# A change to a kernel

A Trainium2 kernel in Tile for eight cores. Each change is traced through the code before it is run; then its result is given, and at the end why.

## The inputs

From the reference program:

~~~python
kernel_name = 'mk_conv_attn_hybrid_d2_conv_nhwc768_r2_c5be90'
~~~

The reference program's inputs, by name, type and shape, before any split over the cores:

~~~text
x: bfloat16 [4, 32, 32, 384]
L0_conv_in_proj_w: bfloat16 [384, 384]
L0_conv_conv_w: bfloat16 [192, 1, 3, 3]
L0_conv_conv_b: bfloat16 [192]
L0_conv_x_proj_w: bfloat16 [4, 56, 192]
L0_conv_dt_projs_w: bfloat16 [4, 192, 24]
L0_conv_dt_projs_b: bfloat16 [4, 192]
L0_conv_A_logs: bfloat16 [768, 16]
L0_conv_Ds: bfloat16 [768]
L0_conv_out_norm_g: bfloat16 [192]
L0_conv_out_norm_b: bfloat16 [192]
L0_conv_out_proj_w: bfloat16 [384, 192]
L1_attn_w_qkv: bfloat16 [384, 1152]
L1_attn_b_qkv: bfloat16 [1152]
L1_attn_w_proj: bfloat16 [384, 384]
L1_attn_b_proj: bfloat16 [384]
L1_ffn_router_w: bfloat16 [384, 8]
L1_ffn_w1: bfloat16 [8, 384, 1536]
L1_ffn_b1: bfloat16 [8, 1536]
L1_ffn_w2: bfloat16 [8, 1536, 384]
L1_ffn_b2: bfloat16 [8, 384]
~~~

## The kernel

This version passes the check below. Parts that the changes do not touch are left out, as marked.

~~~python
import numpy as np
import ml_dtypes
import concourse.bass as bass
from concourse import mybir
from concourse.replica_groups import get_cc_xor_peer_info
BF = mybir.dt.bfloat16
F32 = mybir.dt.float32
F16 = mybir.dt.float16
U32 = mybir.dt.uint32
I32 = mybir.dt.int32
ALU = mybir.AluOpType
ACT = mybir.ActivationFunctionType
ENG = mybir.EngineType
PSUM = bass.MemoryType.PSUM
DRAM = bass.MemoryType.DRAM
ALL = [list(range(8))]
def input_shard_spec():
    c8 = ("core_a", "core_b", "hbm")
    return {
        "x": (("core_a", "core_b"), None, None, None),
        "L1_ffn_w1": (c8, None, None),
        "L1_ffn_b1": (c8, None),
        "L1_ffn_w2": (c8, None, None),
        "L1_ffn_b2": (c8, None),
    }
def _bf_consts():
    e = np.eye(128, dtype=np.float32)
    s2 = np.zeros((128, 128), np.float32)
    s2[:64, :64] = np.eye(64)
    s2[64:, :64] = np.eye(64)
    i = np.arange(128)
    ust = (i[:, None] < i[None, :]).astype(np.float32)
    ones = np.ones((128, 128), np.float32)
    bd = np.kron(np.eye(4), np.ones((32, 32))).astype(np.float32) / np.sqrt(np.float32(32.0))
    g = np.arange(384) // 12
    m2 = np.zeros((128, 384), np.float32)
    m2[:32] = g[None, :] == np.arange(32)[:, None]
    return (np.concatenate([e, m2], 1).astype(ml_dtypes.bfloat16),
            np.concatenate([s2, ust, ones, bd], 1).astype(ml_dtypes.bfloat16))
def _half_consts():
    t = np.zeros((128, 96), np.float32)
    t[:, 0:32] = np.arange(32)
    j = np.arange(32)
    t[:, 32:64] = 4 * np.arange(128)[:, None] + 512 * (j // 4) + j % 4 - 2048
    t[:32, 64:96] = np.eye(32)
    return t.astype(np.float16)
def _core_table():
    t = np.zeros((8, 128, 112), np.float32)
    g = np.arange(384) // 12
    m = (g[:, None] == np.arange(32)[None, :]).astype(np.float32) / 12.0
    m = m.reshape(3, 128, 32).transpose(1, 0, 2).reshape(128, 96)
    for r in range(8):
        t[r, :, 0] = r % 2
        t[r, :, 1] = 1 - r % 2
        t[r, :, 16:112] = m
    return t
def kernel(tc, ins, outs):
    nc = tc.nc
    pe, ve, se, gp, sy = nc.tensor, nc.vector, nc.scalar, nc.gpsimd, nc.sync
# ... lines 60 to 69 left out
    with (
        tc.tile_pool(name="const", bufs=1) as cp,
        tc.tile_pool(name="dram", bufs=1, space=DRAM) as dp,
    ):
        cbf = cp.tile([128, 512], BF, name="cbf")
        cb2 = cp.tile([128, 512], BF, name="cb2")
        ctab = cp.tile([128, 112], F32, name="ctab")
        iot = cp.tile([128, 96], F16, name="iot")
        tokv = iot[:, 32:64]
        idh = iot[0:32, 64:96]
        ident = cbf[:, 0:128]
# ... lines 81 to 84 left out
        phalf = cp.tile([128, 8], F32, name="phalf")
        ve.memset(phalf[:], -0.5)
        def rstd_of(out_ap, var_ap, eps, pool, n):
            p = var_ap.shape[0]
            v = pool.tile([128, n], F32, name="rs_v", tag="rs_v", bufs=2)
            ve.tensor_scalar(v[0:p], var_ap, eps, None, ALU.add)
            gp.tensor_tensor(out_ap, v[0:p], phalf[0:p, 0:n], ALU.pow)
        gsz = cp.tile([128, 4, 192], BF, name="gsz")
        woT = cp.tile([128, 2, 384], BF, name="woT")
        xres = cp.tile([128, 4, 384], BF, name="xres")
        yf0 = cp.tile([128, 1024], BF, name="yf0")
        yf1 = cp.tile([64, 512], BF, name="yf1")
        yp1 = cp.tile([64, 512], BF, name="yp1")
        yin0 = cp.tile([128, 512], BF, name="yin0")
        yin1 = cp.tile([64, 512], BF, name="yin1")
        vkp = cp.tile([128, 384], BF, name="vkp")
        ohall = cp.tile([128, 8, 32], BF, name="ohall")
        xall = nc.dram_tensor("xall", [8, 128, 1536], BF)
        eall = nc.dram_tensor("eall", [8, 4, 128, 384], BF)
        peer = {}
        def open_peer():
            cm = tc.collective(replica_groups=ALL, shared_outs=[yin0[:], yin1[:], vkp[:], ohall[:], xall[:, :, :]], sems=5)
            peer["cm"], peer["cc"], peer["n"] = cm, cm.__enter__(), 0
        def to_peer(dst, src_of):
            cc = peer["cc"]
            sem = cc.sems[peer["n"]]
            peer["n"] += 1
            for arm in tc.SwitchCoreId([ENG.Pool], n=512):
                pi = get_cc_xor_peer_info(arm.logical, 1, node_id_4=arm.node_id_4)
                cc.remote_dma(dst, src_of(arm.logical % 2), remote_sem=sem, pid=pi.peer_pid,
                              routing_id=pi.peer_routing_id, dma_engine_mask=pi.peer_dma_mask)
                cc.wait_inc(sem, bin(pi.peer_dma_mask).count("1"), acquire=[dst])
        with (
            tc.tile_pool(name="scan", bufs=1) as sp,
        ):
            wpool = tc.tile_pool(name="psW", bufs=1, space=PSUM)
            tpool = tc.tile_pool(name="psT", bufs=1, space=PSUM)
            ypool = tc.tile_pool(name="psY", bufs=2, space=PSUM)
            ppool = tc.tile_pool(name="psP", bufs=4, space=PSUM)
# ... lines 124 to 127 left out
            def pst(shape, dt, tag="t"):
                return psum[tag].tile(shape, dt, name="ps_" + tag, tag=tag)
            y0 = [pst([128, 512], F32, "y") for _ in range(2)]
            y1 = pst([128, 512], F32, "w")
            xs0 = sp.tile([128, 1024], BF, name="xs0")
            xs1 = sp.tile([128, 1024], BF, name="xs1")
            dd = sp.tile([128, 3, 1024], F32, name="dd")
            duT = sp.tile([128, 3, 8, 128], BF, name="duT")
            bcT = sp.tile([128, 64, 8], BF, name="bcT")
            cTf = sp.tile([128, 32, 8], F32, name="cTf")
            Aa = sp.tile([128, 3, 16], F32, name="Aa")
            dg0 = sp.tile([128, 128], BF, name="dg0")
            dg1 = sp.tile([64, 192], BF, name="dg1")
            c_dr = dp.tile([64, 1024], BF, name="c_dr")
            nm2 = sp.tile([128, 3, 2], BF, name="nm2")
            winT = sp.tile([128, 3, 384], BF, name="winT")
            du = sp.tile([128, 3, 1024], BF, name="du")
            brow = sp.tile([1, 192], BF, name="brow")
            pre = tc.tile_pool(name="pre", bufs=1, side="right")
            pp = pre.__enter__()
            se.preload_act_table(ACT.Exp)
            warm = pp.tile([128, 512], BF, name="warm")
            ve.memset(warm[:], 0.0)
            xt = pp.tile([128, 8, 384], BF, name="xt")
# ... lines 152 to 160 left out
            w_in = pp.tile([128, 3, 384], BF, name="w_in")
# ... lines 162 to 164 left out
            cw = pp.tile([128, 2, 9], BF, name="cw")
            cwd = ins["L0_conv_conv_w"].rearrange("c o a b -> c (o a b)")
            cvb = pp.tile([128, 2], BF, name="cvb")
            cbd = ins["L0_conv_conv_b"].rearrange("(c o) -> c o", o=1)
            xpw = pp.tile([56, 2, 192], BF, name="xpw")
            dtw = pp.tile([128, 2, 2, 24], BF, name="dtw")
# ... lines 171 to 175 left out
            alog = pp.tile([128, 3, 16], BF, name="alog")
            dtb = pp.tile([128, 3], BF, name="dtb")
            dsk = pp.tile([128, 2, 2], BF, name="dsk")
            def one(ap):
                return ap.rearrange("e c n -> (e c) n")
            def oneac(ap):
                return ap.rearrange("e c a n -> (e c) a n")
# ... lines 183 to 201 left out
            msc.__enter__()
            def filler(n):
                for _ in range(n):
                    pe.matmul(y0[0][:], warm[:, 0:128], warm[:], start=True, stop=True)
            filler(14)
            xh0 = pp.tile([128, 34, 34], BF, name="xh0")
            xh1 = pp.tile([128, 34, 34], BF, name="xh1")
            wd = pp.tile([128, 2, 2, 256], BF, name="wd")
            ae = pp.tile([128, 3, 16], F32, name="ae")
            cwf = pp.tile([128, 2, 9], F32, name="cwf")
            cwt = pp.tile([128, 2, 9], F32, name="cwt")
            gp.memset(xh0[:], 0.0)
            gp.memset(xh1[:], 0.0)
            gp.memset(wd[:, :, :, 128:256], 0.0)
            gp.memset(wd[64:128, :, 1, 0:128], 0.0)
            gp.tensor_scalar(cwf[:], cw[:], ctab[:, 1:2], 1.0, ALU.mult, ALU.mult)
            for t in range(2):
                gp.tensor_scalar(cwt[:, t].rearrange("p (a b) -> p a b", a=3),
                                 cw[:, t].rearrange("p (a b) -> p b a", a=3), ctab[:, 0:1], 1.0, ALU.mult, ALU.mult)
            gp.tensor_tensor(cwf[:], cwf[:], cwt[:], ALU.add)
            cdg = pp.tile([128, 9, 128], BF, name="cdg")
            cd1 = pp.tile([128, 6, 2, 64], BF, name="cd1")
            gp.affine_select(cdg[:], cwf[:, 0].unsqueeze(2).broadcast_to([128, 9, 128]), [[0, 9], [-1, 128]],
                             ALU.is_equal, 0.0, base=0, channel_multiplier=1)
            xT = pp.tile([128, 3, 1024], BF, name="xT")
            st = pp.tile([128, 3, 2, 6], F32, name="st")
            mv = pp.tile([128, 3, 2], F32, name="mv")
            for k in range(3):
                ps = pst([128, 8, 128], BF, "p")
                for q in range(8):
                    pe.transpose(ps[:, q], xt[:, q, 128 * k:128 * k + 128], ident)
                se.copy(xT[:, k], ps[:].rearrange("p a b -> p (a b)"))
                for i in range(2):
                    ve.bn_stats(st[:, k, i], xT[:, k, 512 * i:512 * i + 512])
                ve.bn_aggr(mv[:, k], st[:, k].rearrange("p a b -> p (a b)"))
            gp.tensor_scalar(ae[:], alog[:], 78.0, None, ALU.min)
            wraw = pp.tile([128, 3, 384], BF, name="wraw")
            for k in range(3):
                ps = pst([128, 3, 128], BF, "p" if k else "t")
                for o in range(3):
                    pe.transpose(ps[:, o], w_in[:, o, 128 * k:128 * k + 128], ident)
                se.copy(wraw[:, k], ps[:].rearrange("p a b -> p (a b)"))
            xpT = pp.tile([128, 2, 64], BF, name="xpT")
            gp.memset(xpT[64:128, 1], 0.0)
            dtT = pp.tile([24, 2, 192], BF, name="dtT")
            for a in range(2):
                ps = pst([128, 4, 128], BF, "t" if a else "p")
                for ct in range(2):
                    n = 128 - 64 * ct
                    pe.transpose(ps[0:n, ct, 0:56], xpw[:, a, 128 * ct:128 * ct + n], ident[0:56, 0:56])
                    pe.transpose(ps[0:24, 2 + ct, 0:n], dtw[0:n, a, ct], ident[0:n, 0:n])
                se.copy(dtT[:, a], ps[0:24, 2:4].rearrange("p a b -> p (a b)")[:, 0:192])
                for ct in range(2):
                    n = 128 - 64 * ct
                    se.copy(xpT[0:n, ct].rearrange("p (k a n) -> p k a n", k=2, a=2)[:, :, a],
                            ps[0:n, ct, 24:56].rearrange("p (k n) -> p k n", k=2))
            filler(8)
            m2 = pp.tile([128, 3, 1], F32, name="m2")
            ve.tensor_tensor(m2[:], mv[:, :, 0:1], mv[:, :, 0:1], ALU.mult)
            ve.tensor_tensor(mv[:, :, 1:2], mv[:, :, 1:2], m2[:], ALU.add)
# ... lines 262 to 264 left out
            gm = pp.tile([32, 2], F32, name="gm")
            ve.tensor_copy(gm[:], gps[:])
            gv = pp.tile([32, 1], F32, name="gv")
            ve.scalar_tensor_tensor(gv[:], gm[:, 0:1], gm[:, 0:1], gm[:, 1:2], ALU.mult, ALU.subtract)
            ve.tensor_scalar(gv[:], gv[:], -1.0, 1e-5, ALU.mult, ALU.add)
            grs = pp.tile([32, 1], F32, name="grs")
            gp.tensor_tensor(grs[:], gv[:], phalf[0:32, 0:1], ALU.pow)
            gr4 = pp.tile([32, 4], BF, name="gr4")
            ve.tensor_scalar(gr4[:, 2:3], gm[:, 0:1], -1.0, None, ALU.mult)
            ve.scalar_tensor_tensor(gr4[:, 3:4], gm[:, 0:1], -1.0, gr4[:, 2:3], ALU.mult, ALU.subtract)
            ve.tensor_copy(gr4[:, 0:1], grs[:])
            ve.tensor_tensor(gr4[:, 1:2], grs[:], gr4[:, 0:1], ALU.subtract)
            for a in range(2):
                for kt in range(2):
                    n = 128 - 64 * kt
                    ps = pst([128, 192], F32, "p")
                    pe.matmul(ps[0:n], xpw[0:24, a, 128 * kt:128 * kt + n], dtT[:, a], start=True, stop=True)
                    se.copy(wd[0:n, a, kt, 0:128], ps[0:n, 0:128])
                    se.copy(wd[0:n, a, kt, 128 + 64 * a:192 + 64 * a], ps[0:n, 128:192])
            se.activation(ae[:], ae[:], ACT.Exp)
            se.activation(Aa[:], ae[:], ACT.Copy, scale=-1.0)
            se.preload_act_table(ACT.Silu)
            filler(2)
            cps = pst([128, 3, 4], F32, "p")
            for k in range(3):
                pe.matmul(cps[:, k], cbf[0:32, 128 + 128 * k:256 + 128 * k], gr4[:], start=True, stop=True)
            filler(4)
            crs = pp.tile([128, 3], F32, name="crs")
            ve.tensor_copy(nm2[:], cps[:, :, 2:4])
# ... lines 294 to 297 left out
            wc1 = pp.tile([128, 3, 2, 64], BF, name="wc1")
            gp.tensor_copy(wc1[:], winT[:, :, 128:192].unsqueeze(2).broadcast_to([128, 3, 2, 64]))
            gp.memset(cd1[64:128, 3:6], 0.0)
            w6 = cwf[0:64, 1].rearrange("p (a b) -> p a b", a=3)[:, 0::2]
            for i in range(2):
                gp.affine_select(cd1[0:64, 3 * i:3 * i + 3], w6[:, i].unsqueeze(2).unsqueeze(3).broadcast_to([64, 3, 2, 64]),
                                 [[0, 3], [0, 2], [-1, 64]], ALU.is_equal, 0.0, base=0, channel_multiplier=1)
            gp.affine_select(cd1[64:128, 0:3], cwf[64:128, 1, 3:6].unsqueeze(2).unsqueeze(3).broadcast_to([64, 3, 2, 64]),
                             [[0, 3], [0, 2], [-1, 64]], ALU.is_equal, 0.0, base=0, channel_multiplier=1)
            cvf = pp.tile([128, 2], F32, name="cvf")
            gp.tensor_copy(cvf[:], cvb[:])
            dtf = sp.tile([128, 3], F32, name="dtf")
            gp.tensor_copy(dtf[:], dtb[:])
            dsf = pp.tile([128, 2], F32, name="dsf")
# ... lines 312 to 318 left out
            def lw(ct, k):
                return winT[:, k, 0:128] if ct == 0 else wc1[:, k].rearrange("p a b -> p (a b)")
# ... lines 321 to 324 left out
            bcol = pp.tile([128, 2], F32, name="bcol")
            ve.tensor_copy(bcol[:], bps[:, :, 0])
            ve.tensor_tensor(bcol[:], bcol[:], bps[:, :, 1], ALU.add)
            for ct in range(2):
                for hf in range(2):
# ... lines 330 to 335 left out
                    else:
                        dsts = [(0, 64, xh1[0:64, 1 + 16 * hf:17 + 16 * hf, 1:33]),
                                (64, 128, xh1[64:128, 16 * hf:16 + 16 * hf, 1:33])]
                    for lo, hi, dst in dsts:
                        if hf == 0:
                            ve.tensor_scalar(dst, src[lo:hi], bcol[lo:hi, ct:ct + 1], None, ALU.add)
                        else:
                            se.activation(dst, src[lo:hi], ACT.Identity, bias=bcol[lo:hi, ct:ct + 1])
            for ct, xs in enumerate((xs0, xs1)):
                for hf in range(2):
                    pu = pst([128, 512], F32, "p")
                    o = pu[:].rearrange("p (a b) -> p a b", a=16)
                    if ct == 0:
                        for t in range(9):
                            di, dj = t // 3, t % 3
                            pe.matmul(o, cdg[:, t], xh0[:, 16 * hf + di:16 * hf + di + 16, dj:dj + 32], start=(t == 0), stop=(t == 8))
                    else:
                        for dj in range(3):
                            pe.matmul(o, cd1[:, dj].rearrange("p a b -> p (a b)"), xh1[:, 16 * hf:16 * hf + 16, dj:dj + 32], start=(dj == 0), stop=False)
                        for dj in range(3):
                            pe.matmul(o, cd1[:, 3 + dj].rearrange("p a b -> p (a b)"), xh1[:, 16 * hf + 2:16 * hf + 18, dj:dj + 32], start=False, stop=(dj == 2))
                    se.activation(xs[:, 512 * hf:512 * hf + 512], pu[:], ACT.Silu, bias=cvf[:, ct:ct + 1])
            def dts_mm(T, hf):
                pu = y0[hf][:] if T == 2 else (y1[:] if hf == 0 else y0[0][:]) if T == 1 else pst([128, 512], F32, "p")[:]
                dirs = (0, 1) if T == 1 else (T // 2,)
                cs = 128 if T == 1 else 0
                nmm = 2 * len(dirs)
                i = 0
                for a in dirs:
                    for kt, xs in enumerate((xs0, xs1)):
                        if T != 1 or a == 0:
                            rhs = xs[:, 512 * hf:512 * hf + 512]
                        else:
                            lo = 1023 - 512 * hf
                            rhs = xs[:, lo:lo - 512:-1] if hf == 0 else xs[:, 511::-1]
                        pe.matmul(pu, wd[:, a, kt, cs:cs + 128], rhs, start=(i == 0), stop=(i == nmm - 1))
                        i += 1
                return [pu]
            def dts_sp(T, pus):
                for hf in range(2):
                    se.activation(dd[:, T, 512 * hf:512 * hf + 512], pus[hf], ACT.Softplus, bias=dtf[:, T:T + 1])
            def dus(T):
                if T == 0:
                    for hf in range(2):
                        sl = slice(512 * hf, 512 * hf + 512)
                        ve.tensor_tensor(du[:, T, sl], dd[:, T, sl], xs0[:, sl], ALU.mult)
                else:
                    gp.tensor_tensor(du[:, T], dd[:, T], xs0[:], ALU.mult)
            def duts(T):
                if T == 0:
                    for hf in range(2):
                        ps = pst([128, 4, 128], BF, "p")
                        for j in range(4):
                            pe.transpose(ps[:, j], du[:, T, 512 * hf + 128 * j:512 * hf + 128 * j + 128], ident)
                        ve.tensor_copy(duT[:, T, 4 * hf:4 * hf + 4], ps[:])
                else:
                    ps = pst([128, 8, 128], BF)
                    for j in range(8):
                        pe.transpose(ps[:, j], du[:, T, 128 * j:128 * j + 128], ident)
                    se.copy(duT[:, T], ps[:])
            csb = pp.tile([64, 2, 1024], BF, name="csb")
            def bc_rows(hf):
                sl = slice(512 * hf, 512 * hf + 512)
                pc = pst([64, 512], F32, "p")
                for kt, xs in enumerate((xs0, xs1)):
                    pe.matmul(pc[:], xpT[:, kt], xs[:, sl], start=(kt == 0), stop=(kt == 1))
                ve.tensor_copy(csb[:, 0, sl], pc[:])
            dt0 = dts_mm(0, 0)
            bc_rows(0)
# ... lines 405 to 407 left out
            pt_ = pst([128, 8, 64], BF, "p")
            for j in range(8):
                pe.transpose(pt_[:, j], csb[:, 0, 128 * j:128 * j + 128], ident[0:64, 0:64])
            dus(0)
            ve.tensor_copy(bcT[:].rearrange("p n j -> p j n"), pt_[:])
            sy.dma_start(out=c_dr[0:32], in_=csb[32:64, 0])
            duts(0)
            d2 = dts_mm(2, 0) + dts_mm(2, 1)
            ve.tensor_copy(cTf[:].rearrange("p n j -> p j n"), pt_[:, :, 32:64])
            def csb_rev():
                gp.tensor_copy(csb[32:64, 1], csb[32:64, 0, ::-1])
                sy.dma_start(out=c_dr[32:64], in_=csb[32:64, 1])
            ppool.__exit__(None, None, None)
            upool = tc.tile_pool(name="psU", bufs=2, space=PSUM)
            psum["u"] = upool.__enter__()
            W = {}
            def load_late():
                pre.__exit__(None, None, None)
                wlp = tc.tile_pool(name="late", bufs=1, side="right")
                W["pool"] = wlp
                wl = wlp.__enter__()
                W["bsz"] = wl.tile([128, 4, 256], BF, name="bsz")
                W["bszT"] = wl.tile([128, 4, 2, 128], BF, name="bszT")
                gp.memset(W["bsz"][:, :, 192:256], 0.0)
                gp.memset(woT[64:128, 1], 0.0)
                W["base"] = wl.tile([128, 4, 384], F32, name="base")
                W["xrT"] = wl.tile([128, 3, 4, 128], BF, name="xrT")
                W["w_out"] = w_out = wl.tile([128, 3, 192], BF, name="w_out")
                W["gb"] = gb = wl.tile([128, 2, 192], BF, name="gb")
# ... lines 437 to 439 left out
                W["w_qkv"] = w_qkv = wl.tile([128, 3, 1152], BF, name="w_qkv")
                W["b_qkv"] = b_qkv = wl.tile([128, 1152], BF, name="b_qkv")
                W["bpc"] = bpc = wl.tile([128, 3], BF, name="bpc")
                W["wrc"] = wl.tile([128, 3, 16], BF, name="wrc")
                W["wrf"] = wl.tile([128, 3, 8], F32, name="wrf")
                W["prs"] = wl.tile([128, 4, 16], F32, name="prs")
                W["wprT"] = wl.tile([128, 3, 3, 128], BF, name="wprT")
                W["bq"] = bq = wl.tile([128, 3], BF, name="bq")
                W["w_pr"] = w_pr = wl.tile([128, 3, 392], BF, name="w_pr")
                W["b_pr"] = b_pr = wl.tile([128, 392], BF, name="b_pr")
                gp.memset(b_qkv[:], 0.0)
                gp.memset(b_pr[:], 0.0)
                W["w_rt"] = w_rt = wl.tile([128, 3, 8], BF, name="w_rt")
                W["b_1"] = b_1 = wl.tile([128, 12], BF, name="b_1")
                W["b_2"] = b_2 = wl.tile([128, 384], BF, name="b_2")
# ... lines 455 to 465 left out
            with (
                tc.tile_pool(name="dbp", bufs=1) as dbp,
                tc.tile_pool(name="wk", bufs=3) as wk,
                tc.tile_pool(name="cbp", bufs=3) as cbp,
            ):
# ... lines 471 to 478 left out
                def diag(what, a, n):
                    t = dbp.tile([128, 8, 128], BF, name=f"d{what}{a}", bufs=7)
                    dgs[what, a, n] = t
                    col = 32 * (what == "C") + 16 * a + n
                    gp.affine_select(t[:], bcT[:, col].unsqueeze(2).broadcast_to([128, 8, 128]),
                                     [[0, 8], [-1, 128]], ALU.is_equal, 0.0, base=0, channel_multiplier=1)
                def load_c(i):
                    T, n = units[i]
                    if kinds[i] in "PV":
                        cb = cbp.tile([128, 1024], BF, name="cb")
                        cbs[i] = cb
                        for a in range(2):
                            row = (48 * a if T == 1 else 8 * T) + n
                            sy.dma_start(out=cb[64 * a:64 * a + 64], in_=c_dr[row:row + 1].broadcast_to([64, 1024]))
                def exps(i):
                    T, n = units[i]
                    dA = wk.tile([128, 1024], F32, name="dA", bufs=4)
                    dAs[i] = dA
                    se.activation(dA[:], dd[:, T], ACT.Exp, scale=Aa[:, T, n:n + 1])
                def mk_u(i):
                    T, n = units[i]
                    u = pst([128, 1024], F32, "u")
                    us[i] = u
                    for j in range(8):
                        sl = slice(128 * j, 128 * j + 128)
                        if T == 1:
                            pe.matmul(u[0:64, sl], duT[:, 1, j, 0:64], dgs["B", 0, n][:, j], start=True, stop=True)
                            pe.matmul(u[64:128, sl], duT[:, 1, 7 - j, 64:128], dgs["B", 1, n][:, 7 - j, ::-1], start=True, stop=True)
                        else:
                            pe.matmul(u[:, sl], duT[:, T, j], dgs["B", T // 2, n][:, j], start=True, stop=True)
                def scan(i):
                    T, n = units[i]
                    hh = wk.tile([128, 1024], BF, name="hh", bufs=6)
                    hhs[i] = hh
                    if T == 2:
                        ve.tensor_tensor_scan(hh[:, ::-1], dAs[i][:, ::-1], us[i][:, ::-1], 0.0, ALU.mult, ALU.add)
                    else:
                        ve.tensor_tensor_scan(hh[:], dAs[i][:], us[i][:], 0.0, ALU.mult, ALU.add)
                def rev(t, lo, hi):
                    return t[:, 1023 - lo:1023 - hi:-1] if hi < 1024 else t[:, 1023 - lo::-1]
                def mid(i):
                    T, n = units[i]
                    if kinds[i] in "AS":
# ... lines 522 to 525 left out
                        ht = wk.tile([128, 8, 128], BF, name="ht", bufs=4)
# ... lines 527 to 532 left out
                    else:
                        m = wk.tile([128, 1024], BF, name="m")
# ... lines 535 to 561 left out
                def pool_jobs(i):
                    while jobs and jobs[0][0] <= i:
                        jobs.pop(0)[1]()
                def side(i):
# ... lines 566 to 614 left out
                    if i in (21, 24):
# ... lines 616 to 621 left out
                        tz = wk.tile([128, 2, 2, 192], F32, name="tz", bufs=1)
                        zs = wk.tile([128, 2, 192], BF, name="zs", bufs=2)
# ... lines 624 to 645 left out
                def evac_y0():
                    for arm in tc.SwitchCoreId([ENG.Activation], n=128):
                        for hf in range(2):
                            if arm.logical % 2 == 0:
                                se.copy(yf0[:, 512 * hf:512 * hf + 512], y0[hf][:])
                            else:
                                se.copy(yf0[:].rearrange("p (b a) -> p a b", a=32)[:, 16 * hf:16 * hf + 16],
                                        y0[hf][:].rearrange("p (a b) -> p a b", b=32))
                def evac_y1():
                    for arm in tc.SwitchCoreId([ENG.Activation, ENG.DVE], n=128):
                        if arm.logical % 2 == 0:
                            se.copy(yp1[:], y1[64:128, :])
                            ve.tensor_copy(yf1[:], y1[0:64, :])
                        else:
                            for own, t, cpy in ((0, yp1, se.copy), (1, yf1, ve.tensor_copy)):
                                yv = t[:].rearrange("p (b a) -> p a b", a=32)
                                for hf in range(2):
                                    cpy(yv[:, 16 * hf:16 * hf + 16],
                                        y1[64 * hf:64 * hf + 64, :].rearrange("p (a b) -> p a b", b=32)[:, :, 16 * own:16 * own + 16])
                    to_peer(yin1[:], lambda s: yp1[:])
                NU = len(units)
# ... lines 667 to 671 left out
                d1 = dts_mm(1, 0)
                for i in range(1, 4):
                    exps(i)
                dts_sp(2, d2)
                nacc = 0
                for i in range(NU + 3):
# ... lines 678 to 687 left out
                    if i == 1:
                        d1 += dts_mm(1, 1)
                        dts_sp(1, d1)
                    if i == 2:
                        for hf in range(2):
# ... lines 693 to 718 left out
        cc, base = peer["cc"], W["base"]
        with (
            tc.tile_pool(name="tk", bufs=1) as tp,
            tc.tile_pool(name="tk_ps", bufs=7, space=PSUM) as tq,
            tc.tile_pool(name="tk_z", bufs=1, space=PSUM) as tz,
            tc.manual_schedule(engines={ENG.PE, ENG.Activation, ENG.DVE, ENG.Pool}),
        ):
            def pst(shape, dt):
                return tq.tile(shape, dt, name="tps", tag="a")
            def tt(shape, dt, name):
                return tp.tile(shape, dt, name=name)
            w_1 = tp.tile([128, 3, 1536], BF, name="w_1")
            w_2 = tp.tile([128, 12, 384], BF, name="w_2")
# ... lines 732 to 745 left out
            def route(arm, x):
                return get_cc_xor_peer_info(arm.logical, x, node_id_4=arm.node_id_4)
            def route_from(arm, r):
                return get_cc_xor_peer_info(arm.logical + r, r, node_id_4=arm.node_id_4)
            def filler(n):
                if n:
                    ps = tz.tile([128, 512], F32, name="tz", tag="z")
                    for _ in range(n):
                        pe.matmul(ps[:], zer[:, 0:128], zer[:], start=True, stop=True)
            x2 = tt([128, 4, 384], F32, "x2")
            x3 = tt([128, 4, 384], F32, "x3")
            class Norm:
                def __init__(self, nm, eps):
                    self.st = tt([128, 4, 6], F32, "st" + nm)
                    self.mv = tt([128, 4, 2], F32, "mv" + nm)
                    self.v = tt([128, 4], F32, "v" + nm)
                    self.rs = tt([128, 4], F32, "rs" + nm)
                    self.nb = tt([128, 4], F32, "nb" + nm)
                    self.eps = eps
                def bn(self, q, src):
                    ve.bn_stats(self.st[:, q], src)
                def ag(self, q):
                    ve.bn_aggr(self.mv[:, q], self.st[:, q])
                def rstd(self, q0, n):
                    sl = slice(q0, q0 + n)
                    ve.tensor_scalar(self.v[:, sl], self.mv[:, sl, 1], self.eps, None, ALU.add)
                    gp.tensor_tensor(self.rs[:, sl], self.v[:, sl], phalf[:, 0:n], ALU.pow)
                def nbias(self, q0, n):
                    sl = slice(q0, q0 + n)
                    ve.scalar_tensor_tensor(self.nb[:, sl], self.mv[:, sl, 0], -1.0, self.rs[:, sl], ALU.mult, ALU.mult)
# ... lines 776 to 791 left out
            def center(q):
                ve.scalar_tensor_tensor(yg[:, q, 0:192], yps[q][:], ny.mv[:, q, 0:1], gsz[:, q], ALU.subtract, ALU.mult)
                ps = pst([128, 2, 128], BF)
                for ct in range(2):
                    pe.transpose(ps[:, ct], yg[:, q, 128 * ct:128 * ct + 128], ident)
                se.copy(ygT[:, q], ps[:])
# ... lines 798 to 815 left out
            def x2_mm(q):
                ps = x2p[q] = pst([128, 384], F32)
                for ct in range(2):
                    pe.matmul(ps[:], ygT[:, q, ct], woT[:, ct], start=(ct == 0), stop=(ct == 1))
            def x2_of(q):
                ps = x2p[q]
                ve.scalar_tensor_tensor(x2[:, q], ps[:], ny.rs[:, q:q + 1], base[:, q], ALU.mult, ALU.add)
            def t1_of(q):
                if q != 3:
                    se.activation(t1[:, q, 0:384], x2[:, q], ACT.Identity, scale=na.rs[:, q:q + 1], bias=na.nb[:, q:q + 1])
                else:
                    ve.tensor_scalar(t1[:, q, 0:384], x2[:, q], na.rs[:, q:q + 1], na.nb[:, q:q + 1], ALU.mult, ALU.add)
            gm = [pst([128, 385], F32) for _ in range(3)]
            gs = pst([1, 384], F32)
            def gram(q):
                for j in range(3):
                    pe.matmul(gm[j][:], t1[:, q, 128 * j:128 * j + 128], t1[:, q, 0:385], start=(q == 0), stop=(q == 2))
                pe.matmul(gs[:], t1[:, q, 384:385], t1[:, q, 0:384], start=(q == 0), stop=(q == 2))
# ... lines 834 to 861 left out
            def t1T_of(q, cpy):
                ps = pst([128, 3, 128], BF)
                for k in range(3):
                    pe.transpose(ps[:, k], t1[:, q, 128 * k:128 * k + 128], ident)
                return lambda: cpy(t1T[:, :, q], ps[:])
# ... lines 867 to 904 left out
            def q_part(g):
                ps = pst([128, 512], F32)
                for k in range(3):
                    pe.matmul(ps[:], w_qkv[:, k, 128 * g:128 * g + 128], t1T[:, k].rearrange("p a b -> p (a b)"), start=(k == 0), stop=(k == 2))
                se.activation(qT[:, g], ps[:], ACT.Identity, bias=bqf[:, g:g + 1])
# ... lines 910 to 931 left out
            def x3_of(q):
                ps = pst([128, 392], F32)
                for g in range(3):
                    pe.matmul(ps[:], qT[:, g, 128 * q:128 * q + 128], wpp[:, g], start=(g == 0), stop=False)
                pe.matmul(ps[:], ones, b_pr[:], start=False, stop=True)
                ve.tensor_tensor(x3[:, q], ps[:, 0:384], x2[:, q], ALU.add)
                return lambda: ve.tensor_tensor(lg[:, q], ps[:, 384:392], lr[:, q, 0:8], ALU.add)
            def stat_f(q):
                nf.bn(q, x3[:, q])
                nf.ag(q)
                nf.rstd(q, 1)
            def send_f(q0, n):
                nf.nbias(q0, n)
                for q in range(q0, q0 + n):
                    se.activation(xf[:, q], x3[:, q], ACT.Identity, scale=nf.rs[:, q:q + 1], bias=nf.nb[:, q:q + 1])
                return cc.remote_dma_broadcast_einops(
                    xall[:, :, :].rearrange("r p f -> p r f")[:, :, 384 * q0:384 * (q0 + n)], xf[:, q0:q0 + n].rearrange("p a f -> p (a f)"),
                    remote_sem=cc.sems[4], repeat="R p f -> S p R f")
# ... lines 950 to 1123 left out
~~~

## The check

Each version is built for the chip and then run in the instruction-level simulator with its race detector on. The run must end, and the outputs must be finite and agree with the reference within bounds. A version can fail by a data race, a semaphore race, a deadlock, NaN or inf, wrong values, a read of memory that it has not written, or a refusal by the build. The simulator fills memory that was never written with NaN and refuses most reads of bytes that still belong to an earlier tile. Tile gives a tile its slot at its first write; tiles of one tag take their slots in the order in which the code first writes them, while other ready work may be reordered; a deadlock over slots is found when the kernel is built.

## Change 1, to the kernel above

~~~diff
--- before.py
+++ after.py
@@ -24,7 +24,6 @@
         "L1_ffn_b2": (c8, None),
     }
 def _bf_consts():
-    e = np.eye(128, dtype=np.float32)
     s2 = np.zeros((128, 128), np.float32)
     s2[:64, :64] = np.eye(64)
     s2[64:, :64] = np.eye(64)
@@ -35,7 +34,7 @@
     g = np.arange(384) // 12
     m2 = np.zeros((128, 384), np.float32)
     m2[:32] = g[None, :] == np.arange(32)[:, None]
-    return (np.concatenate([e, m2], 1).astype(ml_dtypes.bfloat16),
+    return (m2[:32].astype(ml_dtypes.bfloat16),
             np.concatenate([s2, ust, ones, bd], 1).astype(ml_dtypes.bfloat16))
 def _half_consts():
     t = np.zeros((128, 96), np.float32)
@@ -71,13 +70,16 @@
         tc.tile_pool(name="const", bufs=1) as cp,
         tc.tile_pool(name="dram", bufs=1, space=DRAM) as dp,
     ):
-        cbf = cp.tile([128, 512], BF, name="cbf")
+        cbf = cp.tile([32, 384], BF, name="cbf")
         cb2 = cp.tile([128, 512], BF, name="cb2")
         ctab = cp.tile([128, 112], F32, name="ctab")
         iot = cp.tile([128, 96], F16, name="iot")
         tokv = iot[:, 32:64]
         idh = iot[0:32, 64:96]
-        ident = cbf[:, 0:128]
+        idt = cp.tile([128, 128], BF, name="idt")
+        ident = idt[:]
+        gp.memset(idt[:], 1.0)
+        gp.affine_select(idt[:], idt[:], [[-1, 128]], ALU.is_equal, 0.0, base=0, channel_multiplier=1)
         sel2 = cb2[:, 0:128]
         ustr = cb2[:, 128:256]
         ones = cb2[:, 256:384]
@@ -131,6 +133,7 @@
             y1 = pst([128, 512], F32, "w")
             xs0 = sp.tile([128, 1024], BF, name="xs0")
             xs1 = sp.tile([128, 1024], BF, name="xs1")
+            s1 = sp.tile([128, 512], BF, name="s1")
             dd = sp.tile([128, 3, 1024], F32, name="dd")
             duT = sp.tile([128, 3, 8, 128], BF, name="duT")
             bcT = sp.tile([128, 64, 8], BF, name="bcT")
@@ -205,7 +208,7 @@
                     pe.matmul(y0[0][:], warm[:, 0:128], warm[:], start=True, stop=True)
             filler(14)
             xh0 = pp.tile([128, 34, 34], BF, name="xh0")
-            xh1 = pp.tile([128, 34, 34], BF, name="xh1")
+            xh1 = pp.tile([128, 18, 34], BF, name="xh1")
             wd = pp.tile([128, 2, 2, 256], BF, name="wd")
             ae = pp.tile([128, 3, 16], F32, name="ae")
             cwf = pp.tile([128, 2, 9], F32, name="cwf")
@@ -213,52 +216,47 @@
             gp.memset(xh0[:], 0.0)
             gp.memset(xh1[:], 0.0)
             gp.memset(wd[:, :, :, 128:256], 0.0)
-            gp.memset(wd[64:128, :, 1, 0:128], 0.0)
             gp.tensor_scalar(cwf[:], cw[:], ctab[:, 1:2], 1.0, ALU.mult, ALU.mult)
             for t in range(2):
                 gp.tensor_scalar(cwt[:, t].rearrange("p (a b) -> p a b", a=3),
                                  cw[:, t].rearrange("p (a b) -> p b a", a=3), ctab[:, 0:1], 1.0, ALU.mult, ALU.mult)
             gp.tensor_tensor(cwf[:], cwf[:], cwt[:], ALU.add)
             cdg = pp.tile([128, 9, 128], BF, name="cdg")
-            cd1 = pp.tile([128, 6, 2, 64], BF, name="cd1")
+            cd1 = pp.tile([128, 3, 128], BF, name="cd1")
             gp.affine_select(cdg[:], cwf[:, 0].unsqueeze(2).broadcast_to([128, 9, 128]), [[0, 9], [-1, 128]],
                              ALU.is_equal, 0.0, base=0, channel_multiplier=1)
+            gp.affine_select(cd1[:], cwf[:, 1, 3:6].unsqueeze(2).broadcast_to([128, 3, 128]), [[0, 3], [-1, 128]],
+                             ALU.is_equal, 0.0, base=0, channel_multiplier=1)
+            seld = sp.tile([128, 2, 2, 64], BF, name="seld")
+            gp.tensor_copy(seld[:], ident.rearrange("p (a c) -> p a c", a=2).unsqueeze(2).broadcast_to([128, 2, 2, 64]))
             xT = pp.tile([128, 3, 1024], BF, name="xT")
             st = pp.tile([128, 3, 2, 6], F32, name="st")
             mv = pp.tile([128, 3, 2], F32, name="mv")
-            for k in range(3):
+            sq = pp.tile([128, 1024], BF, name="sq")
+            for k in (2, 0, 1):
                 ps = pst([128, 8, 128], BF, "p")
                 for q in range(8):
                     pe.transpose(ps[:, q], xt[:, q, 128 * k:128 * k + 128], ident)
-                se.copy(xT[:, k], ps[:].rearrange("p a b -> p (a b)"))
-                for i in range(2):
-                    ve.bn_stats(st[:, k, i], xT[:, k, 512 * i:512 * i + 512])
-                ve.bn_aggr(mv[:, k], st[:, k].rearrange("p a b -> p (a b)"))
-            gp.tensor_scalar(ae[:], alog[:], 78.0, None, ALU.min)
+                pf = ps[:].rearrange("p a b -> p (a b)")
+                if k == 2:
+                    se.activation(xT[:, k], pf, ACT.Copy, accum_out=mv[:, k, 0:1])
+                    se.activation(sq[:], xT[:, k], ACT.Square, accum_out=mv[:, k, 1:2])
+                else:
+                    for i in range(2):
+                        ve.bn_stats(st[:, k, i], pf[:, 512 * i:512 * i + 512])
+                    ve.bn_aggr(mv[:, k], st[:, k].rearrange("p a b -> p (a b)"))
+                    se.copy(xT[:, k], pf)
             wraw = pp.tile([128, 3, 384], BF, name="wraw")
             for k in range(3):
                 ps = pst([128, 3, 128], BF, "p" if k else "t")
                 for o in range(3):
                     pe.transpose(ps[:, o], w_in[:, o, 128 * k:128 * k + 128], ident)
                 se.copy(wraw[:, k], ps[:].rearrange("p a b -> p (a b)"))
-            xpT = pp.tile([128, 2, 64], BF, name="xpT")
-            gp.memset(xpT[64:128, 1], 0.0)
-            dtT = pp.tile([24, 2, 192], BF, name="dtT")
-            for a in range(2):
-                ps = pst([128, 4, 128], BF, "t" if a else "p")
-                for ct in range(2):
-                    n = 128 - 64 * ct
-                    pe.transpose(ps[0:n, ct, 0:56], xpw[:, a, 128 * ct:128 * ct + n], ident[0:56, 0:56])
-                    pe.transpose(ps[0:24, 2 + ct, 0:n], dtw[0:n, a, ct], ident[0:n, 0:n])
-                se.copy(dtT[:, a], ps[0:24, 2:4].rearrange("p a b -> p (a b)")[:, 0:192])
-                for ct in range(2):
-                    n = 128 - 64 * ct
-                    se.copy(xpT[0:n, ct].rearrange("p (k a n) -> p k a n", k=2, a=2)[:, :, a],
-                            ps[0:n, ct, 24:56].rearrange("p (k n) -> p k n", k=2))
-            filler(8)
-            m2 = pp.tile([128, 3, 1], F32, name="m2")
-            ve.tensor_tensor(m2[:], mv[:, :, 0:1], mv[:, :, 0:1], ALU.mult)
-            ve.tensor_tensor(mv[:, :, 1:2], mv[:, :, 1:2], m2[:], ALU.add)
+            filler(5)
+            m2 = pp.tile([128, 2, 1], F32, name="m2")
+            ve.tensor_scalar(mv[:, 2], mv[:, 2], 1.0 / 1024.0, None, ALU.mult)
+            ve.tensor_tensor(m2[:], mv[:, 0:2, 0:1], mv[:, 0:2, 0:1], ALU.mult)
+            ve.tensor_tensor(mv[:, 0:2, 1:2], mv[:, 0:2, 1:2], m2[:], ALU.add)
             gps = pst([32, 2], F32, "p")
             for k in range(3):
                 pe.matmul(gps[:], ctab[:, 16 + 32 * k:48 + 32 * k], mv[:, k], start=(k == 0), stop=(k == 2))
@@ -268,26 +266,16 @@
             ve.scalar_tensor_tensor(gv[:], gm[:, 0:1], gm[:, 0:1], gm[:, 1:2], ALU.mult, ALU.subtract)
             ve.tensor_scalar(gv[:], gv[:], -1.0, 1e-5, ALU.mult, ALU.add)
             grs = pp.tile([32, 1], F32, name="grs")
+            filler(6)
             gp.tensor_tensor(grs[:], gv[:], phalf[0:32, 0:1], ALU.pow)
             gr4 = pp.tile([32, 4], BF, name="gr4")
             ve.tensor_scalar(gr4[:, 2:3], gm[:, 0:1], -1.0, None, ALU.mult)
             ve.scalar_tensor_tensor(gr4[:, 3:4], gm[:, 0:1], -1.0, gr4[:, 2:3], ALU.mult, ALU.subtract)
             ve.tensor_copy(gr4[:, 0:1], grs[:])
             ve.tensor_tensor(gr4[:, 1:2], grs[:], gr4[:, 0:1], ALU.subtract)
-            for a in range(2):
-                for kt in range(2):
-                    n = 128 - 64 * kt
-                    ps = pst([128, 192], F32, "p")
-                    pe.matmul(ps[0:n], xpw[0:24, a, 128 * kt:128 * kt + n], dtT[:, a], start=True, stop=True)
-                    se.copy(wd[0:n, a, kt, 0:128], ps[0:n, 0:128])
-                    se.copy(wd[0:n, a, kt, 128 + 64 * a:192 + 64 * a], ps[0:n, 128:192])
-            se.activation(ae[:], ae[:], ACT.Exp)
-            se.activation(Aa[:], ae[:], ACT.Copy, scale=-1.0)
-            se.preload_act_table(ACT.Silu)
-            filler(2)
             cps = pst([128, 3, 4], F32, "p")
             for k in range(3):
-                pe.matmul(cps[:, k], cbf[0:32, 128 + 128 * k:256 + 128 * k], gr4[:], start=True, stop=True)
+                pe.matmul(cps[:, k], cbf[:, 128 * k:128 * k + 128], gr4[:], start=True, stop=True)
             filler(4)
             crs = pp.tile([128, 3], F32, name="crs")
             ve.tensor_copy(nm2[:], cps[:, :, 2:4])
@@ -297,15 +285,9 @@
                 ve.tensor_scalar(winT[:, k, 0:192], wraw[:, k, 0:192], crs[:, k:k + 1], None, ALU.mult)
             wc1 = pp.tile([128, 3, 2, 64], BF, name="wc1")
             gp.tensor_copy(wc1[:], winT[:, :, 128:192].unsqueeze(2).broadcast_to([128, 3, 2, 64]))
-            gp.memset(cd1[64:128, 3:6], 0.0)
-            w6 = cwf[0:64, 1].rearrange("p (a b) -> p a b", a=3)[:, 0::2]
-            for i in range(2):
-                gp.affine_select(cd1[0:64, 3 * i:3 * i + 3], w6[:, i].unsqueeze(2).unsqueeze(3).broadcast_to([64, 3, 2, 64]),
-                                 [[0, 3], [0, 2], [-1, 64]], ALU.is_equal, 0.0, base=0, channel_multiplier=1)
-            gp.affine_select(cd1[64:128, 0:3], cwf[64:128, 1, 3:6].unsqueeze(2).unsqueeze(3).broadcast_to([64, 3, 2, 64]),
-                             [[0, 3], [0, 2], [-1, 64]], ALU.is_equal, 0.0, base=0, channel_multiplier=1)
             cvf = pp.tile([128, 2], F32, name="cvf")
             gp.tensor_copy(cvf[:], cvb[:])
+            gp.tensor_scalar(ae[:], alog[:], 78.0, None, ALU.min)
             dtf = sp.tile([128, 3], F32, name="dtf")
             gp.tensor_copy(dtf[:], dtb[:])
             dsf = pp.tile([128, 2], F32, name="dsf")
@@ -334,27 +316,21 @@
                     if ct == 0:
                         dsts = [(0, 128, xh0[:, 1 + 16 * hf:17 + 16 * hf, 1:33])]
                     else:
-                        dsts = [(0, 64, xh1[0:64, 1 + 16 * hf:17 + 16 * hf, 1:33]),
-                                (64, 128, xh1[64:128, 16 * hf:16 + 16 * hf, 1:33])]
-                    for lo, hi, dst in dsts:
+                        dsts = [(64 * hf, 64 * hf + 64, xh1[64 * hf:64 * hf + 64, 1:17, 1:33])]
                         if hf == 0:
-                            ve.tensor_scalar(dst, src[lo:hi], bcol[lo:hi, ct:ct + 1], None, ALU.add)
+                            src2, dst2 = src[64:128, 15:16], xh1[64:128, 0:1, 1:33]
                         else:
-                            se.activation(dst, src[lo:hi], ACT.Identity, bias=bcol[lo:hi, ct:ct + 1])
-            for ct, xs in enumerate((xs0, xs1)):
-                for hf in range(2):
-                    pu = pst([128, 512], F32, "p")
-                    o = pu[:].rearrange("p (a b) -> p a b", a=16)
-                    if ct == 0:
-                        for t in range(9):
-                            di, dj = t // 3, t % 3
-                            pe.matmul(o, cdg[:, t], xh0[:, 16 * hf + di:16 * hf + di + 16, dj:dj + 32], start=(t == 0), stop=(t == 8))
-                    else:
-                        for dj in range(3):
-                            pe.matmul(o, cd1[:, dj].rearrange("p a b -> p (a b)"), xh1[:, 16 * hf:16 * hf + 16, dj:dj + 32], start=(dj == 0), stop=False)
-                        for dj in range(3):
-                            pe.matmul(o, cd1[:, 3 + dj].rearrange("p a b -> p (a b)"), xh1[:, 16 * hf + 2:16 * hf + 18, dj:dj + 32], start=False, stop=(dj == 2))
-                    se.activation(xs[:, 512 * hf:512 * hf + 512], pu[:], ACT.Silu, bias=cvf[:, ct:ct + 1])
+                            src2, dst2 = src[0:64, 0:1], xh1[0:64, 17:18, 1:33]
+                        dsts.append((64 - 64 * hf, 128 - 64 * hf, dst2))
+                    for j, (lo, hi, dst) in enumerate(dsts):
+                        sr = src2 if j else src[lo:hi]
+                        if hf == 0:
+                            ve.tensor_scalar(dst, sr, bcol[lo:hi, ct:ct + 1], None, ALU.add)
+                        else:
+                            se.activation(dst, sr, ACT.Identity, bias=bcol[lo:hi, ct:ct + 1])
+            se.activation(ae[:], ae[:], ACT.Exp)
+            se.activation(Aa[:], ae[:], ACT.Copy, scale=-1.0)
+            se.preload_act_table(ACT.Silu)
             def dts_mm(T, hf):
                 pu = y0[hf][:] if T == 2 else (y1[:] if hf == 0 else y0[0][:]) if T == 1 else pst([128, 512], F32, "p")[:]
                 dirs = (0, 1) if T == 1 else (T // 2,)
@@ -362,13 +338,14 @@
                 nmm = 2 * len(dirs)
                 i = 0
                 for a in dirs:
-                    for kt, xs in enumerate((xs0, xs1)):
-                        if T != 1 or a == 0:
-                            rhs = xs[:, 512 * hf:512 * hf + 512]
+                    for kt in range(2):
+                        rv = T == 1 and a == 1
+                        q = 1 - hf if rv else hf
+                        if kt == 0:
+                            rhs, lh = xs0[:, 512 * q:512 * q + 512], wd[:, a, 0, cs:cs + 128]
                         else:
-                            lo = 1023 - 512 * hf
-                            rhs = xs[:, lo:lo - 512:-1] if hf == 0 else xs[:, 511::-1]
-                        pe.matmul(pu, wd[:, a, kt, cs:cs + 128], rhs, start=(i == 0), stop=(i == nmm - 1))
+                            rhs, lh = s1[64 * q:64 * q + 64, :], wd[64 * q:64 * q + 64, a, 1, cs:cs + 128]
+                        pe.matmul(pu, lh, rhs[:, ::-1] if rv else rhs, start=(i == 0), stop=(i == nmm - 1))
                         i += 1
                 return [pu]
             def dts_sp(T, pus):
@@ -397,22 +374,73 @@
             def bc_rows(hf):
                 sl = slice(512 * hf, 512 * hf + 512)
                 pc = pst([64, 512], F32, "p")
-                for kt, xs in enumerate((xs0, xs1)):
-                    pe.matmul(pc[:], xpT[:, kt], xs[:, sl], start=(kt == 0), stop=(kt == 1))
+                pe.matmul(pc[:], xpT[:, 0], xs0[:, sl], start=True, stop=False)
+                pe.matmul(pc[:], xpT[64 * hf:64 * hf + 64, 1], s1[64 * hf:64 * hf + 64, :], start=False, stop=True)
                 ve.tensor_copy(csb[:, 0, sl], pc[:])
+            def conv0(hf):
+                pu = pst([128, 512], F32, "p")
+                o = pu[:].rearrange("p (a b) -> p a b", a=16)
+                for t in range(9):
+                    di, dj = t // 3, t % 3
+                    pe.matmul(o, cdg[:, t], xh0[:, 16 * hf + di:16 * hf + di + 16, dj:dj + 32], start=(t == 0), stop=(t == 8))
+                se.activation(xs0[:, 512 * hf:512 * hf + 512], pu[:], ACT.Silu, bias=cvf[:, 0:1])
+            def conv1_mm():
+                pu = pst([128, 512], F32, "p")
+                o = pu[:].rearrange("p (a b) -> p a b", a=16)
+                for dj in range(3):
+                    pe.matmul(o, cd1[:, dj], xh1[:, 1:17, dj:dj + 32], start=(dj == 0), stop=(dj == 2))
+                return pu
+            def conv1(pu):
+                ca = pp.tile([128, 16, 32], F32, name="ca")
+                for i, t in enumerate((0, 1, 2, 6, 7, 8)):
+                    src = xh1[:, t // 3:t // 3 + 16, t % 3:t % 3 + 32]
+                    if i == 0:
+                        ve.tensor_scalar(ca[:], src, cwf[:, 1, t:t + 1], None, ALU.mult)
+                    else:
+                        ve.scalar_tensor_tensor(ca[:], src, cwf[:, 1, t:t + 1], ca[:], ALU.mult, ALU.add)
+                ve.tensor_tensor(ca[:], ca[:], pu[:].rearrange("p (a b) -> p a b", a=16), ALU.add)
+                se.activation(s1[:], ca[:].rearrange("p a b -> p (a b)"), ACT.Silu, bias=cvf[:, 1:2])
+            conv0(0)
+            pu1 = conv1_mm()
+            xpT = pp.tile([128, 2, 64], BF, name="xpT")
+            dtT = pp.tile([24, 2, 192], BF, name="dtT")
+            for a in range(2):
+                ps = pst([128, 4, 128], BF, "t" if a else "p")
+                for ct in range(2):
+                    n = 128 - 64 * ct
+                    pe.transpose(ps[0:n, ct, 0:56], xpw[:, a, 128 * ct:128 * ct + n], ident[0:56, 0:56])
+                    pe.transpose(ps[0:24, 2 + ct, 0:n], dtw[0:n, a, ct], ident[0:n, 0:n])
+                pe.transpose(ps[64:128, 1, 0:56], xpw[:, a, 128:192], ident[0:56, 0:56])
+                se.copy(dtT[:, a], ps[0:24, 2:4].rearrange("p a b -> p (a b)")[:, 0:192])
+                for ct in range(2):
+                    se.copy(xpT[:, ct].rearrange("p (k a n) -> p k a n", k=2, a=2)[:, :, a],
+                            ps[:, ct, 24:56].rearrange("p (k n) -> p k n", k=2))
+            conv0(1)
+            conv1(pu1)
+            for a in range(2):
+                for kt in range(2):
+                    ps = pst([128, 192], F32, "p")
+                    if kt == 0:
+                        pe.matmul(ps[:], xpw[0:24, a, 0:128], dtT[:, a], start=True, stop=True)
+                    else:
+                        for hf in range(2):
+                            pe.matmul(ps[64 * hf:64 * hf + 64], xpw[0:24, a, 128:192], dtT[:, a], start=True, stop=True)
+                    se.copy(wd[:, a, kt, 0:128], ps[:, 0:128])
+                    se.copy(wd[:, a, kt, 128 + 64 * a:192 + 64 * a], ps[:, 128:192])
             dt0 = dts_mm(0, 0)
             bc_rows(0)
             dt1 = dts_mm(0, 1)
             bc_rows(1)
             dts_sp(0, dt0 + dt1)
-            pt_ = pst([128, 8, 64], BF, "p")
+            pt_ = pst([128, 8, 64], BF)
             for j in range(8):
                 pe.transpose(pt_[:, j], csb[:, 0, 128 * j:128 * j + 128], ident[0:64, 0:64])
+            ve.tensor_copy(bcT[:, 0:16].rearrange("p n j -> p j n"), pt_[:, :, 0:16])
             dus(0)
-            ve.tensor_copy(bcT[:].rearrange("p n j -> p j n"), pt_[:])
             sy.dma_start(out=c_dr[0:32], in_=csb[32:64, 0])
+            d2 = dts_mm(2, 0) + dts_mm(2, 1)
             duts(0)
-            d2 = dts_mm(2, 0) + dts_mm(2, 1)
+            ve.tensor_copy(bcT[:, 16:64].rearrange("p n j -> p j n"), pt_[:, :, 16:64])
             ve.tensor_copy(cTf[:].rearrange("p n j -> p j n"), pt_[:, :, 32:64])
             def csb_rev():
                 gp.tensor_copy(csb[32:64, 1], csb[32:64, 0, ::-1])
@@ -672,6 +700,10 @@
                 d1 = dts_mm(1, 0)
                 for i in range(1, 4):
                     exps(i)
+                    if i < 3:
+                        ps = pst([128, 512], F32)
+                        pe.matmul(ps[:], seld[:, i - 1].rearrange("p a c -> p (a c)"), s1[:], start=True, stop=True)
+                        se.copy(xs1[:, 512 * (i - 1):512 * i], ps[:])
                 dts_sp(2, d2)
                 nacc = 0
                 for i in range(NU + 3):
~~~

### Trace

1. The diff, hunk by hunk.
 - `_bf_consts`: the first array becomes `m2[:32]`, shape (32, 384).
 - Constants: `cbf` becomes [32, 384]. A new `idt` is built on Pool, and `ident` is its AP.
 - `s1` [128, 512] joins pool `scan`.
 - `xh1` shrinks to 18 rows and `cd1` to [128, 3, 128]. One `wd` memset goes; `seld` and `sq` come; the statistics are reworked.
 - The `xpT`/`dtT`/`wd` construction and the Exp/Silu preload move later.
 - `cps` reads `cbf[:, 128*k:...]`.
 - The `xh1` fill is rewritten.
 - `dts_mm`, `bc_rows` and the convolutions now use `s1`, with K=64 matmuls.
 - `pt_` moves from tag "p" to "t"; the `bcT` copy is split; `d2` precedes `duts(0)`.
 - Before the unit loop, `xs1` is rebuilt through `seld` on tag "t".

2. Identity. `gp.memset(idt[:], 1.0)` fills all 128 columns. `affine_select` with `[[-1, 128]]` and `channel_multiplier=1` keeps an element where p - j = 0 and writes 0.0 elsewhere. Every transpose reads `ident` after these in program order, so Tile orders Pool before PE. The slices `ident[0:56, 0:56]` and `ident[0:64, 0:64]` are in range.

3. `cbf`. The old matmul used rows 0:32, columns 128 onward, which is `m2[:32]`. The new one uses columns 128k to 128k+127, ending at 384 for k=2. `gr4` is [32, 4], so K=32 matches. The DMA that loads `cbf` is left out; source and tile shapes still agree with each other.

4. Statistics. Does `mv[:, 2]` hold the same quantities as the other rows? For k=2, `accum_out=mv[:, k, 0:1]` receives the sum of 1024 values, and the Square pass the sum of squares. Both are fp32 and both are scaled by 1/1024. Rows 0 and 1 get mean and variance, then `m2[:]` adds mean squared. All three rows are (mean, E[x²]). For k=0,1 `bn_stats` reads bf16 PSUM in runs of 512, and VectorE may read any dtype from PSUM, as the Trainium skill says under PSUM. The ACT copy of the same bank is a second reader, which Tile serialises by bank. `xT` is written for every k.

5. `xh1` halves. hf=0: partitions 0:64 rows 1..16 get image rows 0..15, and partitions 64:128 row 0 gets `src[64:128, 15:16]`, image row 15. hf=1: partitions 64:128 rows 1..16 get image rows 16..31, and partitions 0:64 row 17 gets `src[0:64, 0:1]`, image row 16. The outer halo rows and side columns stay zero from `gp.memset(xh1[:], 0.0)`. Both partition halves of `src` carry the same channels, because `wc1` duplicates them. `bcol[lo:hi]` matches the partitions of each `sr`. With ct=0 only j=0 runs, so `src2` is never needed.

6. Convolution taps. `conv1_mm` uses `cd1[:, dj]`, the diagonal of `cwf[:, 1, 3+dj]`, over rows 1:17: the middle row. The DVE loop takes t = 0,1,2 with rows 0:16 and t = 6,7,8 with rows 2:18, inside 18. The nine taps are each counted once. i=0 writes `ca` before any read, and `pu1` is the only PSUM input of the last add. Rows 64:128 of `cw` column 1 were already consumed by the old `cwf[64:128, 1, 3:6]`; the load is left out, but whole `cw` was already multiplied.

7. `xpT` and `wd`. Is the lower half of `ct=1` written? `pe.transpose(ps[64:128, 1, 0:56], xpw[:, a, 128:192], ...)` fills it, next to `ps[0:64, 1, 0:56]`, so `ps[:, 1, 24:56]` is complete. For kt=1, two matmuls write `ps[0:64]` and `ps[64:128]`; their start flags clear different quadrants. `wd` columns 0:128 are then written on 128 partitions, covering the removed memset; columns 128:256 are still zeroed before the 64-column copy.

8. `dts_mm` indices. T=1, a=1, hf=0: q=1, reversed `xs0[:, 512:1024]` runs 1023..512, as before; hf=1 gives 511..0. `s1[64*q:64*q+64]` holds pixels 512q onward, and the weight slice starts on the same partition. K=64 at partition 0 or 64 is a legal row position. `bc_rows` pairs `xpT[64*hf:...]` and `s1[64*hf:...]` likewise.

9. Could different row tiles collide in one bank? The Trainium skill, under PSUM, warns of two TensorE writes from different row tiles into one bank and quadrant. In `y1` the sequence is K=128, rows 0:64, K=128, rows 64:128. The two half tiles never follow each other in that bank: a full-array matmul of the same accumulation separates them and overlaps the row groups of both. For T=0 and T=2 a bank sees one full and one half matmul. The full matmul shares row groups with its neighbour, and matmuls start and complete in program order.

10. Slots of tag "p" (four). `conv0(0)`, `pu1`, the a=0 transpose tile and `conv0(1)` occupy four. The first `wd` tile needs the `conv0(0)` slot, freed by its Silu. `pu1` is freed by the `ca` add, which needs no further slot. Later `dt0` and `dt1` are held with two `pc` tiles; `csb` copies and `dts_sp(0)` free them before `duts(0)` demands two. No cycle.

11. Tag "t" (one slot). `pt_` takes it after the a=1 tile's copies. Its last reader is the `cTf` copy; `duts(0)` uses "p" and `d2` uses `y0`. The two `seld` tiles of 2 KiB follow in turn, each freed by its `se.copy`. The `bcT` parts 0:16 and 16:64 cover 64 columns.

12. `xs1`. `seld[p, a, r, c]` is 1 where p = 64a + c, so the product is `s1[64a+c]` on both partition halves. i=1 writes columns 0:512, i=2 writes 512:1024. `seld` and `s1` live in `scan`, so the exit of `pre` does not touch them. Printed earlier readers of `xs1` have all been converted; lines 667 to 671 and the body at `i == 2` are left out.

13. Space. Added are 1024 + 512 + 2048 + 2048 + 256 bytes, and about 2.1 KiB goes from `cbf`, `xh1` and `cd1`. Net growth is under 4 KiB; the total cannot be formed.

14. Weighing. No printed line gives a fault. The riskiest access is the K=64 read at `s1[64*q:64*q+64, :]` with the matching `wd` rows. The `ps[64*hf:64*hf+64]` matmuls and full-partition copies supply those weights, and step 9 orders the bank. Residual doubt lies in unseen users of `xs1` or `cbf`. The forecast is a pass.

Verdict before the run: it passes the check (chance of passing: 77 in 100).

### Result

The version failed with a data race.

~~~text
concourse.bass_interp.WorkerRaceCondition: Worker process crashed during simulation: 1 (exit code 1), 2 (exit code 1), 3 (exit code 1), 4 (exit code 1), 5 (exit code 1), 6 (exit code 1), 7 (exit code 1), 8 (exit code 1)
Worker 1 raised bass_rust.PsumBankConflict: PSUM bank conflict (core 0): PE WRITE(ps_w_146) and the earlier PE WRITE(ps_w_146) both use PSUM bank 0, partitions 0-31, and nothing orders them: the earlier instruction is PE instruction #319 and engine PE is only synchronized with PE instructions through #299. PSUM collision: two Tensor Engine matmuls from different row tiles (stationary operands at SBUF partitions 0 and 64, tiling mode 64x128) write the same PSUM bank quadrant (partitions 0-127 and 0-127) without ordering. The PE array runs different row tiles of one tiling mode concurrently; on  [cut]
Prior Instruction I-1067 :  PE Matmult out=[dt.float32@ps_w_146_set:[[512, 128], [1, 512]]] in=[dt.bfloat16@s1_149_set:[[512, 64], [1, 512]], dt.bfloat16@wd_735_set+384:[[1024, 64], [1, 128]]] start_tensor_calc=False stop_tensor_calc=False tile_size=(64, 128) tile_position=(0, 0) ldweights=False  layer=timed_kernel
Current Instruction I-1069 :  PE Matmult out=[dt.float32@ps_w_146_set:[[512, 128], [1, 512]]] in=[dt.bfloat16@s1_149_set+33279:[[512, 64], [-1, 512]], dt.bfloat16@wd_735_set+66432:[[1024, 64], [1, 128]]] start_tensor_calc=False stop_tensor_calc=True tile_size=(64, 128) tile_position=(64, 0) ldweights=False  update:S[PE_88]+=4 layer=timed_kernel
Prior Instruction Traceback:
File "kernel.py", line 700, in kernel
d1 = dts_mm(1, 0)
File "kernel.py", line 348, in dts_mm
pe.matmul(pu, lh, rhs[:, ::-1] if rv else rhs, start=(i == 0), stop=(i == nmm - 1))
~~~

## Trying a fix

The message names two PE writes to `ps_w_146`, which is `y1`, with stationary operands at partitions 0 and 64. In `dts_mm(1, 0)`, `a=0` gives `q=0`: I-1067 reads `wd` +384 at tile (0, 0). `a=1` gives `q=1`: I-1069 reads `s1` +33279 = 64*512+511 and `wd` +66432 = 64*1024+896 at (64, 0). The change's `s1[64 * q:...]` line set this off. The K=128 matmul between them, on which step 9 relied, adds no wait; the message puts PE's synchronization at #299, before #319. `dts_mm(1, 1)` makes the same pair in `y0[0]`. Both halves can use one row tile. `xs1[0:64]` already receives all 1024 pixels through `seld`, so T=1 can read it there, once `dts_mm(1, 0)` follows the fill. Other banks see one half tile per group.

~~~diff
--- before.py
+++ after.py
@@ -345,5 +345,7 @@
                             rhs, lh = xs0[:, 512 * q:512 * q + 512], wd[:, a, 0, cs:cs + 128]
                         else:
-                            rhs, lh = s1[64 * q:64 * q + 64, :], wd[64 * q:64 * q + 64, a, 1, cs:cs + 128]
+                            r = 0 if T == 1 else 64 * q
+                            rhs = xs1[0:64, 512 * q:512 * q + 512] if T == 1 else s1[r:r + 64, :]
+                            lh = wd[r:r + 64, a, 1, cs:cs + 128]
                         pe.matmul(pu, lh, rhs[:, ::-1] if rv else rhs, start=(i == 0), stop=(i == nmm - 1))
                         i += 1
@@ -698,5 +700,4 @@
                 exps(0)
                 mk_u(0)
-                d1 = dts_mm(1, 0)
                 for i in range(1, 4):
                     exps(i)
@@ -705,4 +706,5 @@
                         pe.matmul(ps[:], seld[:, i - 1].rearrange("p a c -> p (a c)"), s1[:], start=True, stop=True)
                         se.copy(xs1[:, 512 * (i - 1):512 * i], ps[:])
+                d1 = dts_mm(1, 0)
                 dts_sp(2, d2)
                 nacc = 0
~~~

Both T=1 half matmuls now sit at row tile 0 in `y1` and in `y0[0]`, so the reported pair is gone. The one-hot copy leaves the bf16 values of `s1` unchanged. No tile or byte is added. The later `dts_mm(1, 0)` waits for two ACT copies, and `dA` has four slots for units 0 to 3, so no cycle appears. Doubt remains over unit-loop code that the first run never reached and over left-out users of `cbf`. Chance of passing: 78 in 100.

The patched version passed the check.

The run confirms that the patched version passes, not that each hunk is needed; it was not run on a chip. The patch cures the fault: both T=1 half matmuls of a bank start at partition 0. It gives up reading `s1` directly for T=1, and `dts_mm(1, 0)` now waits for the two copies into `xs1`. No other printed bank needs mending.

## Why change 1 failed

The rule that decides the case is on the Trainium skill's PSUM page: different row tiles may not write one PSUM bank at the same time, and software must synchronize them. Before the change `dts_mm` gave each matmul 128 contraction rows, with zeros in the rows of `wd` that a 64-row half does not need, so no bank there saw two row tiles.

The page measures error 1004 for such overlaps on trn2. Whether the full-array matmul keeps this pair apart on a chip was not run.

The trace in hindsight. Step 9 found the right place and quoted the right hazard, then closed it wrongly. It took "separates them and overlaps the row groups of both" and "start and complete in program order" for the synchronization that software owes. Tile gives two TensorE instructions on one bank queue order only, which is not enough across row tiles. One row position for both halves, as in the patched version, is a remedy.

Step 8 called the K=64 positions legal, which is true of each matmul alone. Step 14 carried the error of step 9 on: its "No printed line gives a fault" and "step 9 orders the bank" are both false. Step 1 is also wrong to give the convolutions K=64 matmuls: `cdg[:, t]` and `cd1[:, dj]` keep 128 rows, and only `dts_mm` and `bc_rows` have K=64 reads of `s1`.

To carry over. When a change splits a contraction into parts that start on different row tiles, such as K=64 halves at partitions 0 and 64, list the row positions of all matmuls that write each quadrant of each PSUM bank. Two different row tiles of one tiling mode in one bank and quadrant need a real wait or an explicit drain, separate PSUM tiles, or operands moved to one position; a full-array matmul between them did not satisfy the checker.
